# A change to a kernel

A Trainium2 kernel in raw Bass. Each change is traced through the code before it is run; then its result is given, and at the end why.

## The inputs

From the reference program:

~~~python
kernel_name = 'mk_gps_d2_gnn_r8_07d691'
~~~

The reference program's inputs, by name, type and shape:

~~~text
x: float32 [2000, 256]
src: int32 [64000]
dst: int32 [64000]
edge_attr_128: float32 [64000, 128]
edge_attr_16: float32 [64000, 16]
edge_attr_4: float32 [64000, 4]
edge_weight: float32 [64000]
L0_gnn_w1: float32 [256, 64]
L0_gnn_b1: float32 [64]
L0_gnn_kw1: float32 [128, 32]
L0_gnn_kb1: float32 [32]
L0_gnn_kw2: float32 [32, 4160]
L0_gnn_kb2: float32 [4160]
L0_gnn_w2: float32 [64, 256]
L0_gnn_b2: float32 [256]
L0_gnn_g_in: float32 [256]
L0_gnn_be_in: float32 [256]
L0_gnn_m_in: float32 [256]
L0_gnn_v_in: float32 [256]
L0_gnn_g_msg: float32 [64]
L0_gnn_be_msg: float32 [64]
L0_gnn_m_msg: float32 [64]
L0_gnn_v_msg: float32 [64]
L0_gnn_g_upd: float32 [64]
L0_gnn_be_upd: float32 [64]
L0_gnn_m_upd: float32 [64]
L0_gnn_v_upd: float32 [64]
L0_gnn_g_out: float32 [256]
L0_gnn_be_out: float32 [256]
L0_gnn_m_out: float32 [256]
L0_gnn_v_out: float32 [256]
L0_mix_w_qkv: float32 [256, 768]
L0_mix_b_qkv: float32 [768]
L0_mix_kln_g: float32 [32]
L0_mix_kln_b: float32 [32]
L0_mix_vln_g: float32 [32]
L0_mix_vln_b: float32 [32]
L0_mix_w1: float32 [256, 256]
L0_mix_b1: float32 [256]
L0_mix_w2: float32 [256, 256]
L0_mix_b2: float32 [256]
L0_ffn_weight: float32 [256, 256]
L0_ffn_bias: float32 [256]
L1_gnn_W_up0: float32 [64, 64]
L1_gnn_W_up1: float32 [64, 64]
L1_gnn_M1: float32 [16, 64]
L1_gnn_M2: float32 [64, 64]
L1_gnn_M3: float32 [64, 64]
L1_gnn_M4: float32 [64, 256]
L1_gnn_W_lin0: float32 [64, 64]
L1_gnn_W_lin1: float32 [64, 64]
L1_gnn_Wsc0: float32 [64, 64]
L1_gnn_Wsc1: float32 [64, 64]
L1_gnn_Wc0: float32 [64, 5]
L1_gnn_Wc1: float32 [64, 4]
L1_gnn_WB0: float32 [64, 64]
L1_gnn_WB1: float32 [64, 64]
L1_gnn_gamma0: float32 [64]
L1_gnn_beta0: float32 [64]
L1_gnn_gamma1: float32 [64]
L1_mix_Wqkv: float32 [1536, 256]
L1_mix_Wout: float32 [256, 512]
L1_mix_bout: float32 [256]
L1_ffn_attention_mask: float32 [8, 1, 1, 512]
L1_ffn_wr: float32 [256, 1]
L1_ffn_br: float32 [1]
L1_ffn_w1: float32 [256, 1024]
L1_ffn_b1: float32 [1024]
L1_ffn_w2: float32 [1024, 256]
L1_ffn_b2: float32 [256]
~~~

## The kernel

This version passes the check below. Parts that the changes do not touch are left out, as marked.

~~~python
from contextlib import ExitStack
import concourse.bass as bass
from concourse import mybir
F32 = mybir.dt.float32
I32 = mybir.dt.int32
F32R = mybir.dt.float32r
BF16 = mybir.dt.bfloat16
ALU = mybir.AluOpType
ACT = mybir.ActivationFunctionType
AX = mybir.AxisListType
P = 128
N, D, E = 2000, 256, 64000
NT = (N + P - 1) // P
NPAD = NT * P
LAST = N - (NT - 1) * P
ET = E // P
WIN = 8
NW = N + WIN
H = 64
KH = 32
GR = 5
QT = ET // 4
QB = 5
NB = QT // QB
XT_ = QT + 2
CH = H + 1 + KH
MIX0 = 4
LEAD = 8
AAT = MIX0 + 4 * NT + 6
H1AT = [AAT + 4 + 2 * i for i in range(8)]
MOAT = [H1AT[-1] + 2 + 3 * i for i in range(8)]
ETP = 512
ROUND = 24
ROUNDS = -(-ET // ROUND)
QR = ROUND // 4
NQ = ROUNDS * QR
NO = NQ // 2
MLPS = 3 * NO + 4
RBS = ROUNDS + 1
OCT = 8 * P
NSLOT = 3
NCH = 500
EPS = 1e-5
SMALL = 1720
NA = 5
ARENA = 32256
RING = 7744
SEL = N // 2 - 1
class Area:
    def __init__(self, tensor, start, end):
        self.tensor, self.at, self.end = tensor, start, end
    def take(self, n):
        a = self.at
        self.at += n
        assert self.at <= self.end, (self.at, self.end)
        return self.tensor[:, a:a + n]
def build(nc, A, out):
    ctx = ExitStack()
    with ctx:
        def sb(name, cols, dt=F32, parts=P):
            return ctx.enter_context(nc.sbuf_tensor(name, [parts, cols], dt))
        def sem(name):
            return ctx.enter_context(nc.semaphore(name))
        arena = sb("arena", ARENA)
        ring = sb("ring", RING)
        XT = sb("XT", 2 * NPAD)[:, :].rearrange("p (k n) -> p k n", k=2)
# ... lines 67 to 69 left out
        LO = sb("LO", ET)
# ... lines 71 to 75 left out
        npassI = sb("npassI", 2, I32, 1)
        W2S = sb("W2S", 16 * H)[:, :].rearrange("p (q j) -> p q j", q=16)
        wfT = sb("wfT", 512)[:, :].rearrange("p (k c) -> p k c", k=2)
        ps = ctx.enter_context(nc.psum_tensor("ps", [P, 8, 512], F32))
        sm = Area(small, 0, SMALL)
        ident = sm.take(P)
# ... lines 82 to 87 left out
        bnv = sm.take(30).rearrange("p (v c) -> p v c", v=5)
        bns = sm.take(6)
        bnb = sm.take(6)
        bnt = sm.take(6)
        ones = sm.take(P)
        w1g = sm.take(2 * H).rearrange("p (k h) -> p k h", k=2)
# ... lines 94 to 118 left out
        def rows(off):
            return arena[:, off:off + NT * D].rearrange("p (t d) -> p t d", d=D)
        def cols(off, k=2):
            return arena[:, off:off + k * NPAD].rearrange("p (k n) -> p k n", k=k)
        YT = cols(0)
        ROW = rows(4096)
        YROW = rows(8192)
        LT = cols(12288)
        H1T = LT
        MO = cols(4096)
        MT = arena[0:H, 16384:16384 + NPAD]
        EA = arena[:, 8192:9728].rearrange("p (g e) -> p g e", g=3)
        KC = arena[:, 9728:11264].rearrange("p (b g c) -> p b g c", b=3, c=32)
        SQ = arena[:, 11264:11776]
        RT = arena[:, 11776:12032].rearrange("p (g e) -> p g e", g=2)
        AF = arena[:, 12032:12032 + 2 * CH].rearrange("p (g c) -> p g c", g=2)
        OU = arena[:, 18432:23552].rearrange("p (b q e) -> p b q e", b=2, q=16)
        RM = arena[:, 23552:25600].rearrange("p (b t q w) -> p b t q w", b=2, t=4, q=KH)
        MROW = arena[:, 26624:26624 + NT * H].rearrange("p (t h) -> p t h", h=H)
# ... lines 138 to 144 left out
        VS = a1.take(NT * 16)
        r0 = Area(ring, 0, RING)
        MR = r0.take(4 * 4 * CH).rearrange("p (g t c) -> p g t c", g=4, t=4)
        SW = r0.take(2 * 20 * 32).rearrange("p (b t w) -> p b t w", b=2, t=20)
        AFT = r0.take(2 * 160).rearrange("p (b e) -> p b e", b=2)
        UB = r0.take(2 * 160).rearrange("p (b e) -> p b e", b=2)
        U = arena[:, 18432:18432 + NPAD]
# ... lines 152 to 154 left out
        KVM = r0.take(2 * P).rearrange("p (g c) -> p g c", g=2)
        AM = r0.take(512).rearrange("p (g c) -> p g c", g=2)
        GM = r0.take(512).rearrange("p (g c) -> p g c", g=2)
# ... lines 158 to 161 left out
        span = sm.take(2)
# ... lines 163 to 171 left out
        UPR = rows(26752)
# ... lines 173 to 184 left out
        Q = a3.take(2 * 4 * 8 * H).rearrange("p (g s c) -> p g s c", g=2, s=4)
        EV = a3.take(2 * 9 * H).rearrange("p (g b c) -> p g b c", g=2, c=H)
        SS = a3.take(3 * 8 * 32).rearrange("p (o s k w) -> p o s k w", o=3, s=8, k=4)
        OH = a3.take(8 * WIN).rearrange("p (s w) -> p s w", s=8)
# ... lines 189 to 192 left out
        RBF = a3b.take(3 * OCT // 2).rearrange("p (g e) -> p g e", g=3)
        r3 = Area(ring, 0, 2432)
        shv = r3.take(ETP * 4).rearrange("p (t k) -> p t k", k=4)
        AR = arena[:, 18432:22528].rearrange("p (t b c) -> p t b c", b=4, c=64)
        BR = arena[:, 26752:30848].rearrange("p (t b c) -> p t b c", b=4, c=64)
        TMP = [arena[:, 22528 + 512 * i:23040 + 512 * i].rearrange("p (t c) -> p t c", c=64) for i in range(4)]
        BT = cols(12320)
        Y1 = cols(8192)
        OT = cols(18432)
        HT = cols(12320, 8)
        WB = arena[:, 28704:28704 + NPAD]
# ... lines 204 to 211 left out
        fb2 = r4.take(256)
        fw1 = ring[:, 0:2048].rearrange("p (k c) -> p k c", k=2)
        fw2 = r4.take(2048).rearrange("p (m c) -> p m c", m=8)
        OUTR = XT.rearrange("p k n -> p (k n)").rearrange("p (t d) -> p t d", d=D)
        junk = XT[:, 0, 0:N]
        mtab = nc.dram_tensor("mtab", [NPAD, H], F32, kind="Internal").ap()
        utab = nc.dram_tensor("utab", [NPAD, D], F32, kind="Internal").ap()
        lod = nc.dram_tensor("lod", [ET], F32, kind="Internal").ap()
        S = {n: sem(n) for n in (
            "s_zero", "s_idx", "s_const", "s_x", "s_w0", "s_lod", "s_lo", "s_npass", "s_dve", "s_span",
            "s_bnvar", "s_bnstd", "s_bn", "s_lt", "s_msg", "s_mt", "s_mtr", "s_mrow", "s_mtab",
            "s_wc", "s_kv", "s_kvc", "s_mx", "s_vstd", "s_kvt", "s_kvm", "s_A", "s_Am",
            "s_G", "s_Gm", "s_bv", "s_bvm", "s_h1", "s_h1e", "s_mm", "s_moe", "s_mo",
            "s_e", "s_relu", "s_tr", "s_rc", "s_mask", "s_seg", "s_oc", "s_aff", "s_ae", "s_con", "s_conc",
            "s_rmw", "s_step", "s_base",
            "s_u", "s_ue", "s_o0", "s_w1", "s_ff", "s_up", "s_upr", "s_utab", "s_w4", "s_fw1",
            "s_k1", "s_k1q", "s_v1", "s_v1q", "s_v1s", "s_v1std", "s_rk1", "s_v1n", "s_kvt1", "s_vnf",
            "s_kvm1", "s_A1", "s_Am1", "s_G1", "s_Gm1",
            "s_y1", "s_y1e", "s_acc1", "s_mlp", "s_silu", "s_tpw", "s_prod", "s_seg1", "s_ev", "s_turn", "s_rmw1", "s_oh",
            "s_ar", "s_are", "s_b", "s_bt", "s_bte", "s_o", "s_oe", "s_nr", "s_nre", "s_nvar", "s_nstd",
            "s_wb", "s_wbe", "s_wct", "s_wcol", "s_hh", "s_he", "s_yy", "s_out", "s_store", "s_base1")}
        lnr = [[sem(f"{w}{n}") for n in range(4)] for w in ("rowT", "row", "lnvar", "lnstd", "lny", "colT", "col", "xt")]
        rowT, row, lnvar, lnstd, lny, colT, col, xtd = lnr
        gath = [sem(f"gath{k}") for k in range(4)]
        eal = [sem(f"eal{k}") for k in range(3)]
        rbl = [sem(f"rbl{k}") for k in range(3)]
        g1l = [sem(f"g1l{k}") for k in range(NSLOT)]
        block = ctx.enter_context(nc.Block())
        NLOAD = {}
        def fills(n, of, slots):
            return len(range(n % slots, of, slots))
        turned = ps[:, 5, 0:32 * NA]
        pick = ident.rearrange("p (t k w) -> p k t w", t=4, k=4)
        def sums(t):
            return turned.rearrange("p (h w) -> p h w", h=NA)[:, :, WIN * t:WIN * t + WIN]
        def half_of(c):
            return slice(c % 2 * H, (c % 2 + 1) * H)
        def vload(eng):
            eng.wait_ge(S["s_npass"], 1)
            return eng.value_load(npassI[0:1, 0:1], min_val=1, max_val=N // WIN + 1)
        @block.sync
        def _(sp):
            def ld(dst, a, s):
                NLOAD[s] = NLOAD.get(s, 0) + 1
                return sp.dma_start(dst, a).then_inc(S[s], 16)
            ld(drI, A["dst_r"], "s_idx")
            ld(dstI, A["dst_l"], "s_idx")
            sp.wait_ge(S["s_zero"], 2)
            ld(ROW[:, 0:NT - 1, :], A["x"][0:(NT - 1) * P, :].rearrange("(t p) d -> p t d", p=P), "s_x")
            ld(ROW[0:LAST, NT - 1, :], A["x"][(NT - 1) * P:N, :], "s_x")
            ld(ident, A["ident"], "s_const")
            ld(iota8, A["iota8"], "s_const")
            ld(bnv.rearrange("p v c -> p (v c)"), A["bnv"], "s_const")
            ld(ones, A["ones"], "s_const")
            ld(src[:, :], A["src_l"], "s_const")
            ld(ewt[:, :], A["ew"], "s_const")
            ld(mask32, A["mask32"], "s_const")
            ld(w1g.rearrange("p k h -> p (k h)"), A["w1g"], "s_const")
            for d_, n_ in ((kw1, "kw1"), (kb1c, "kb1c"), (idd, "idd"), (w2g, "w2g"), (wV[0:CH, :], "wV"),
                           (bq, "bq"), (b1c, "b1c"), (b2c, "b2c"), (bfc, "bfc"), (boc, "boc"),
                           (l1v.rearrange("p v c -> p (v c)"), "l1v"), (brc, "brc"), (fb1, "fb1"), (wr, "wr"),
                           (bkvr, "bkvr"), (gkv, "gkv"), (bkv, "bkv"),
# ... lines 274 to 278 left out
            for k in range(2):
                ld(XT[:, k, 0:N], A["xT"][k * P:(k + 1) * P, :], "s_w0")
            sp.wait_ge(S["s_span"], 1)
            sp.dma_start(lod.rearrange("(p q) -> p q", q=4), lohi[0:125, 0:4]).then_inc(S["s_lod"], 16)
            sp.wait_ge(S["s_lod"], 16)
            sp.dma_start(LO[:, :], lod.rearrange("(a n) -> a n", a=1).broadcast_to([P, ET])).then_inc(S["s_lo"], 16)
            sp.wait_ge(S["s_mrow"], 2)
            sp.dma_start(mtab.rearrange("(t p) h -> p t h", p=P), MROW).then_inc(S["s_mtab"], 16)
            npass = vload(sp)
            sp.wait_ge(colT[0], 8)
            with sp.Fori(0, npass) as j:
                for n in range(QT):
                    sp.wait_ge(S["s_e"], j * QT + max(n - 3, -1) + 2)
                    sp.dma_start(EA[:, n % 3, :], A["eaT"][:, n * 512:(n + 1) * 512]).then_inc(eal[n % 3], 16)
                for k in range(3):
# ... lines 294 to 330 left out
        def _(pool):
            npass = vload(pool)
            pool.wait_ge(S["s_mtab"], 16)
            with pool.Fori(0, npass) as j:
                for n in range(QT):
                    pool.wait_ge(S["s_seg"], j * QT + max(n - 4, -1) + 2)
                    pool.sem_inc(S["s_step"], 1)
                    for k in range(4):
# ... lines 339 to 354 left out
        def _(act):
            def rows_and_std(v):
                if v:
                    for i in range(NT // 2):
                        act.wait_ge(rowT[v], i + 1)
                        act.activation(ROW[:, 2 * i:2 * i + 2, :].rearrange("p t d -> p (t d)"),
                                       ps[:, 4 + i % 4, :], ACT.Copy).then_inc(row[v], 1)
                act.wait_ge(lnvar[v], 1)
                act.activation(std, var, ACT.Sqrt).then_inc(lnstd[v], 1)
            def cols_out(v):
                for i in range(NT // 2):
                    c, k = divmod(i, 2)
                    act.wait_ge(colT[v], i + 1)
                    act.activation(YT[:, k, 512 * c:512 * c + 512], ps[:, i % 4, :], ACT.Copy).then_inc(col[v], 1)
            act.wait_ge(S["s_bnvar"], 1)
            act.activation(bns, bnt, ACT.Sqrt).then_inc(S["s_bnstd"], 1)
            rows_and_std(0)
            cols_out(0)
            act.wait_ge(col[0], 8)
            act.wait_ge(S["s_bn"], 1)
            for k in range(2):
                act.activation(LT[:, k, :], YT[:, k, :], ACT.Relu, bias=bnb[:, k:k + 1],
                               scale=bns[:, k:k + 1]).then_inc(S["s_lt"], 1)
            for c in range(4):
                act.wait_ge(S["s_msg"], c + 1)
                act.activation(MT[:, 512 * c:512 * c + 512], ps[0:H, c, :], ACT.Relu, bias=bnb[0:H, 2:3],
                               scale=bns[0:H, 2:3]).then_inc(S["s_mt"], 1)
            act.sem_inc(S["s_relu"], 1)
            act.sem_inc(S["s_rc"], 1)
            act.sem_inc(S["s_oc"], 1)
            act.sem_inc(S["s_ae"], 1)
            act.sem_inc(S["s_conc"], 1)
            act.wait_ge(S["s_w0"], 16 * NLOAD["s_w0"])
            npass = vload(act)
            def relu(j, n):
                act.wait_ge(S["s_e"], j * QT + n + 2)
                act.wait_ge(S["s_tr"], j * QT + max(n - 2, -1) + 2)
                act.activation(RT[:, n % 2, :], ps[:, 0, 0:P], ACT.Relu, bias=kb1c[:, 0:1]).then_inc(S["s_relu"], 1)
            def edges(j, n):
                act.wait_ge(S["s_tr"], j * QT + n + 2)
                act.wait_ge(S["s_seg"], j * QT + max(n - 4, -1) + 2)
                act.activation(MR[:, n % 4, :, H + 1:], ps[:, 1, 0:P].rearrange("p (t q) -> p t q", t=4),
                               ACT.Copy).then_inc(S["s_rc"], 1)
            def affine(j, n):
                act.wait_ge(S["s_aff"], j * XT_ + n + 2)
                ins = None
                if n < QT:
                    ins = act.activation(AF[:, n % 2, :], ps[:, 4, 0:CH], ACT.Copy)
                if n >= 2:
                    b, k = divmod(n - 2, QB)
                    if k == 0:
                        act.wait_ge(S["s_con"], j * NB + max(b - 2, -1) + 2)
                    ins = act.activation(AFT[0:CH, b % 2, 32 * k:32 * k + 32].rearrange("p (t w) -> p t w", t=4),
                                         ps[0:CH, 4, P:2 * P].rearrange("p (t w) -> p t w", t=4)[:, :, 0:WIN], ACT.Copy)
                ins.then_inc(S["s_ae"], 1)
            def outer(j, n):
                b, k = divmod(n, QB)
                act.wait_ge(S["s_seg"], j * QT + n + 2)
                if k == 0:
                    act.wait_ge(S["s_con"], j * NB + max(b - 2, -1) + 2)
                act.activation(OU[:, b % 2, :, 32 * k:32 * k + 32].rearrange("p q (t w) -> p q t w", t=4),
                               ps[:, 2 + n % 2, :].rearrange("p (t q w) -> p q t w", t=4, q=16),
                               ACT.Copy).then_inc(S["s_oc"], 1)
            def contracted(j, b):
                act.wait_ge(S["s_con"], j * NB + b + 2)
                act.wait_ge(S["s_rmw"], (j * NB + max(b - 2, -1) + 1) * 20 + 1)
                act.activation(UB[:, b % 2, :], ps[:, 5, 0:160], ACT.Copy).then_inc(S["s_conc"], 1)
            def mix(j, n):
                t, k = divmod(n - MIX0, 4)
# ... lines 424 to 434 left out
                if n in H1AT:
# ... lines 436 to 440 left out
                    act.activation(H1T[:, o, 512 * c:512 * c + 512], ps[:, 6 + i % 2, :], ACT.Gelu,
                                   bias=bvec[:, o:o + 1]).then_inc(S["s_h1e"], 1)
                if n in MOAT:
                    i = MOAT.index(n)
                    c, o = divmod(i, 2)
                    act.wait_ge(S["s_mm"], j * 8 + i + 1)
                    act.activation(MO[:, o, 512 * c:512 * c + 512], ps[:, 6 + i % 2, :], ACT.Identity,
                                   bias=b2c[:, o:o + 1]).then_inc(S["s_moe"], 1)
            with act.Fori(0, npass) as j:
                for n in range(-3, QT + 7):
# ... lines 451 to 473 left out
            def silu(j, o, layer_):
                act.wait_ge(S["s_mlp"], j * MLPS + 3 * o + layer_ + 10)
                act.activation((R1, R2, R3)[layer_].rearrange("p (b e) -> p b e", b=2), ps[:, 0:2, 0:256],
                               ACT.Silu).then_inc(S["s_silu"], 1)
            def collect(j, n, par):
                act.wait_ge(S["s_seg1"], j * NQ + n + 3)
                act.wait_ge(S["s_turn"], j * (NQ + 1) + n + 1)
                sg = ps[:, 4, :].rearrange("p (b c) -> p b c", c=H)
                act.activation(EV[:, par, 0:4, :], sg[:, 0:4, :], ACT.Copy)
                act.activation(EV[:, par, 4:9:2, :], sg[:, 5:8, :], ACT.Copy)
                act.activation(EV[:, par, 5:8:2, :], sg[:, 4:5, :].broadcast_to([P, 2, H]), ACT.Copy).then_inc(S["s_ev"], 1)
            def squares(u):
                for h in range(8):
                    q = act.activation(SQ1[:, 64 * h:64 * h + 64], ps[:, 6, 64 * h:64 * h + 64], ACT.Square,
                                       accum_out=VS1[:, u, h:h + 1])
                return q
# ... lines 490 to 534 left out
            for i in range(NT // 2):
                act.wait_ge(S["s_ar"], i + 1)
                act.activation(AR[:, 2 * i:2 * i + 2, :, :].rearrange("p t b c -> p (t b c)"), ps[:, 4 + i % 4, :],
                               ACT.Copy).then_inc(S["s_are"], 1)
            def back(i):
                c, k = divmod(i, 2)
                act.wait_ge(S["s_bt"], i + 1)
                act.activation(BT[:, k, 512 * c:512 * c + 512], ps[:, i % 4, :], ACT.Copy).then_inc(S["s_bte"], 1)
            for i in range(4):
                back(i)
            for i in range(8):
                c, o = divmod(i, 2)
                act.wait_ge(S["s_y1"], i + 1)
                act.activation(Y1[:, o, 512 * c:512 * c + 512], ps[:, 4 + i % 4, :], ACT.Identity,
                               bias=boc[:, o:o + 1]).then_inc(S["s_y1e"], 1)
            for i in range(4, 8):
                back(i)
            for i in range(8):
                c, k = divmod(i, 2)
                act.wait_ge(S["s_o"], i + 1)
                act.activation(OT[:, k, 512 * c:512 * c + 512], ps[:, 4 + i % 4, :], ACT.Copy).then_inc(S["s_oe"], 1)
            act.wait_ge(S["s_nvar"], 1)
            act.activation(nrm, nrm, ACT.Sqrt).then_inc(S["s_nstd"], 1)
            rows_and_std(3)
            cols_out(3)
            for c in range(4):
                act.wait_ge(S["s_wb"], c + 1)
                act.activation(WB[:, 512 * c:512 * c + 512], ps[:, 4 + c, :], ACT.Identity,
                               bias=brc[:, 0:1]).then_inc(S["s_wbe"], 1)
            for i in range(32):
                c, m = divmod(i, 8)
                act.wait_ge(S["s_hh"], i + 1)
                act.activation(HT[:, m, 512 * c:512 * c + 512], ps[:, i % 4, :], ACT.Gelu_apprx_tanh,
                               bias=fb1[:, m:m + 1]).then_inc(S["s_he"], 1)
        @block.tensor
        def _(pe):
            def to_rows(v):
                pe.wait_ge(xtd[v], 1)
                for i in range(NT // 2):
                    if v == 3:
                        pe.wait_ge(xtd[v], i // 2 + 1)
                    if i >= 4:
                        pe.wait_ge(row[v], i - 3)
                    for t in range(2):
                        for k in range(2):
                            tr = pe.transpose(ps[:, 4 + i % 4, t * D + k * P:t * D + (k + 1) * P],
                                              XT[:, k, (2 * i + t) * P:(2 * i + t + 1) * P], ident)
                    tr.then_inc(rowT[v], 1)
            def to_cols(v):
                for i in range(NT // 2):
                    c, k = divmod(i, 2)
                    pe.wait_ge(lny[v], 4 * c + 4)
                    if i >= 4:
                        pe.wait_ge(col[v], i - 3)
                    for t in range(4):
                        tr = pe.transpose(ps[:, i % 4, t * P:(t + 1) * P], YROW[:, 4 * c + t, k * P:(k + 1) * P], ident)
                    tr.then_inc(colT[v], 1)
            pe.wait_ge(S["s_const"], 16 * NLOAD["s_const"])
            pe.wait_ge(S["s_idx"], 32)
            pe.wait_ge(S["s_span"], 1)
            pe.transpose(ps[0:1, 7, 0:125], span[0:125, 0:1], ident[0:125, 0:125]).then_inc(S["s_span"], 1)
            to_cols(0)
            for c in range(4):
                pe.wait_ge(S["s_lt"], 2)
                for k in range(2):
                    mm = pe.matmul(ps[0:H, c, :], w1g[:, k, :], LT[:, k, 512 * c:512 * c + 512],
                                   start=(k == 0), stop=(k == 1))
                mm.then_inc(S["s_msg"], 1)
            for i in range(2):
                pe.wait_ge(S["s_mt"], 2 * i + 2)
                for t in range(8):
                    n = 8 * i + t
                    tr = pe.transpose(ps[:, 4 + i, t * H:(t + 1) * H], MT[:, n * P:(n + 1) * P], ident[0:H, 0:H])
                tr.then_inc(S["s_mtr"], 1)
            pe.wait_ge(S["s_w0"], 16 * NLOAD["s_w0"])
            pe.wait_ge(S["s_mrow"], 2)
            pe.sem_inc(S["s_e"], 1)
            pe.sem_inc(S["s_tr"], 1)
            pe.sem_inc(S["s_seg"], 1)
            pe.sem_inc(S["s_aff"], 1)
            pe.sem_inc(S["s_con"], 1)
            npass = vload(pe)
            def edge_net(j, n):
                pe.wait_ge(eal[n % 3], (j * fills(n, QT, 3) + n // 3 + 1) * 16)
                pe.wait_ge(S["s_relu"], j * QT + n + 1)
                for t in range(4):
                    mm = pe.matmul(ps[32 * t:32 * t + 32, 0, 0:P], kw1, EA[:, n % 3, t * P:(t + 1) * P],
                                   start=True, stop=True)
                mm.then_inc(S["s_e"], 1)
            def edge_rows(j, n):
                pe.wait_ge(S["s_relu"], j * QT + n + 2)
                pe.wait_ge(S["s_rc"], j * QT + n + 1)
                pe.wait_ge(S["s_mask"], j * QT + n + 1)
                pe.transpose(ps[:, 1, 0:P], RT[:, n % 2, :], ident).then_inc(S["s_tr"], 1)
            def affine(j, n, part):
                if part == 0:
                    pe.wait_ge(S["s_ae"], j * XT_ + n + 1)
                    if n >= 2:
                        tr = pe.transpose(ps[0:CH, 4, P:2 * P], AF[:, n % 2, :], ident)
                        if n >= QT:
                            tr.then_inc(S["s_aff"], 1)
                elif n < QT:
                    pe.wait_ge(S["s_mask"], j * QT + n + 2)
# ... lines 638 to 642 left out
            def outer(j, n):
                pe.wait_ge(S["s_oc"], j * QT + max(n - 2, -1) + 2)
                for t in range(4):
                    for h in range(2):
                        mm = pe.matmul(ps[h * H:(h + 1) * H, 2 + n % 2, t * P:(t + 1) * P], MR[:, n % 4, t, 0:H],
                                       RM[:, n % 2, t, 16 * h:16 * h + 16, :].rearrange("p q w -> p (q w)"),
                                       start=True, stop=True)
                mm.then_inc(S["s_seg"], 1)
            def contract(j, b, part):
                if part == 0:
                    pe.wait_ge(S["s_oc"], j * QT + b * QB + QB + 1)
                    pe.wait_ge(S["s_ae"], j * XT_ + b * QB + QB + 3)
                    pe.wait_ge(S["s_conc"], j * NB + b + 1)
                    pe.matmul(ps[0:H, 5, 0:160], wV[0:CH, :], AFT[0:CH, b % 2, :], start=True, stop=False)
                for q in range(16)[(0, 6, 12)[part]:(6, 12, 16)[part]]:
                    mm = pe.matmul(ps[q % 2 * H:(q % 2 + 1) * H, 5, 0:160], W2S[:, q, :], OU[:, b % 2, q, :],
                                   start=(q == 1), stop=(q >= 14))
                if part == 2:
                    mm.then_inc(S["s_con"], 1)
# ... lines 662 to 796 left out
            def weights(j, n, quad, octet):
                pe.wait_ge(S["s_prod"], j * NQ + n + 3)
                if octet is not None:
                    pe.wait_ge(S["s_silu"], j * MLPS + 3 * octet + 3)
                for a in range(2):
                    c = (2 * quad + a) * P
                    for h in range(2):
                        hs = slice(h * H, (h + 1) * H)
                        mm = pe.matmul(ps[:, 2 + h, a * D:(a + 1) * D], R3[hs, c:c + P], m4[hs, :], start=True, stop=True)
                mm.then_inc(S["s_tpw"], 1)
            def segment(j, n, par, slot):
                pe.wait_ge(S["s_prod"], j * NQ + n + 4)
                pe.wait_ge(S["s_ev"], j * NQ + n + 2)
                for t in range(4):
                    mm = pe.matmul(ps[32 * t:32 * t + 32, 4, :],
                                   SS[:, slot // 2, slot % 2 * 4 + t, :, :].rearrange("p k w -> p (k w)"),
                                   Q[:, par, t, :], start=True, stop=True)
                mm.then_inc(S["s_seg1"], 1)
            def turn(j, n, par):
                pe.wait_ge(S["s_ev"], j * NQ + n + 3)
                pe.wait_ge(S["s_rmw1"], j * 4 * (NQ + 2) + 4 * (n + 2) + 1)
                for m, (b, k) in enumerate(((7, 3), (5, 2), (4, 1), (0, 0), (2, 0))):
                    tr = pe.matmul(turned[:, 32 * m:32 * m + 32], EV[:, par, b:b + 2, :].rearrange("p b c -> p (b c)"),
                                   pick[:, k, :, :], start=True, stop=True)
                tr.then_inc(S["s_turn"], 1)
# ... lines 822 to 887 left out
            def back(i):
                c, k = divmod(i, 2)
                pe.wait_ge(S["s_b"], c // 2 + 1)
                if i >= 4:
                    pe.wait_ge(S["s_bte"], i - 3)
                for t in range(4):
                    tr = pe.transpose(ps[:, i % 4, t * P:(t + 1) * P],
                                      BR[:, 4 * c + t, 2 * k:2 * k + 2, :].rearrange("p b c -> p (b c)"), ident)
                tr.then_inc(S["s_bt"], 1)
# ... lines 897 to 899 left out
            for i in range(8):
                c, o = divmod(i, 2)
                pe.wait_ge(S["s_are"], i + 5) if i < 4 else pe.wait_ge(S["s_y1e"], i - 3)
                for k in range(2):
                    mm = pe.matmul(ps[:, 4 + i % 4, :], GM1[:, k, o * P:(o + 1) * P], YT[:, k, 512 * c:512 * c + 512],
# ... lines 905 to 908 left out
            for i in range(8):
                c, k = divmod(i, 2)
                pe.wait_ge(S["s_bte"], i + 1)
                pe.wait_ge(S["s_oe"], i - 3) if i >= 4 else pe.wait_ge(S["s_y1e"], i + 5)
                pe.matmul(ps[:, 4 + i % 4, :], bdb[:, k, :], BT[:, k, 512 * c:512 * c + 512], start=True, stop=False)
                pe.matmul(ps[:, 4 + i % 4, :], bds[:, k, :], YT[:, k, 512 * c:512 * c + 512], start=False,
# ... lines 915 to 921 left out
            to_cols(3)
            pe.wait_ge(row[3], 8)
            pe.wait_ge(S["s_fw1"], 16)
            for c in range(4):
                pe.wait_ge(col[3], 2 * c + 2)
                for k in range(2):
                    mm = pe.matmul(ps[:, 4 + c, :], wrb[:, k, :], YT[:, k, 512 * c:512 * c + 512],
                                   start=(k == 0), stop=(k == 1))
                mm.then_inc(S["s_wb"], 1)
            for i in range(4):
                pe.wait_ge(S["s_wbe"], 4)
                for t in range(4):
                    tr = pe.transpose(ps[:, 4 + i, t * P:(t + 1) * P], WB[:, (4 * i + t) * P:(4 * i + t + 1) * P], ident)
                tr.then_inc(S["s_wct"], 1)
            for i in range(32):
                c, m = divmod(i, 8)
# ... lines 938 to 953 left out
        def _(dve):
            links = [0]
            def link(ins):
                links[0] += 1
                ins.then_inc(S["s_dve"], 1)
                dve.wait_ge(S["s_dve"], links[0])
            def layer_norm(v):
                for t in range(NT):
                    if v:
                        dve.wait_ge(row[v], t // 2 + 1)
                    ins = dve.bn_stats(st[:, t, :], ROW[:, t, :])
                link(ins)
                for t in range(NT):
                    ins = dve.bn_aggr(mv[:, t, :], st[:, t, :])
                link(ins)
                dve.tensor_scalar(var, mv[:, :, 1], EPS, None, ALU.add).then_inc(lnvar[v], 1)
                dve.wait_ge(lnstd[v], 1)
                link(dve.reciprocal(rs, std))
                for t in range(NT):
                    dve.tensor_scalar(YROW[:, t, :], ROW[:, t, :], mv[:, t, 0:1], rs[:, t:t + 1],
                                      ALU.subtract, ALU.mult).then_inc(lny[v], 1)
            dve.memset(ROW[:, NT - 1, :], 0.0).then_inc(S["s_zero"], 1)
            dve.memset(XT[:, :, N:NPAD], 0.0).then_inc(S["s_zero"], 1)
            dve.memset(vacc[:, :], 0.0)
            dve.memset(dloc[:, ET:], -1.0)
            dve.memset(baseI[:, :], 0)
            dve.wait_ge(S["s_idx"], 32)
            dve.tensor_copy(dstF[:, :], dstI)
            link(dve.tensor_copy(dr, drI))
            dve.memset(MR[:, :, :, H:H + 1], 1.0)
            dve.memset(SW, 0.0)
            drv = dr.rearrange("p (q e) -> p q e", q=4)
            dve.tensor_reduce(lohi[0:125, 0:4], drv, AX.X, ALU.min)
            link(dve.tensor_reduce(lohi[0:125, 4:8], drv, AX.X, ALU.max))
            link(dve.tensor_tensor(cnt3[0:125, 0, 0:4], lohi[0:125, 4:8], lohi[0:125, 0:4], ALU.subtract))
            dve.tensor_reduce(span[0:125, 0:1], cnt3[0:125, 0, 0:4], AX.X, ALU.max).then_inc(S["s_span"], 1)
            dve.wait_ge(S["s_span"], 2)
            link(dve.tensor_reduce(span[0:1, 1:2], ps[0:1, 7, 0:125], AX.X, ALU.max))
            link(dve.tensor_copy(npassI[0:1, 1:2], span[0:1, 1:2]))
            link(dve.tensor_scalar(npassI[0:1, 1:2], npassI[0:1, 1:2], 3, None, ALU.arith_shift_right))
            dve.tensor_scalar(npassI[0:1, 0:1], npassI[0:1, 1:2], 1, None, ALU.add).then_inc(S["s_npass"], 1)
            dve.wait_ge(S["s_const"], 16 * NLOAD["s_const"])
            dve.tensor_scalar(bnt, bnv[:, 3, :], EPS, None, ALU.add).then_inc(S["s_bnvar"], 1)
            dve.wait_ge(S["s_bnstd"], 1)
            link(dve.reciprocal(bns, bns))
            link(dve.tensor_tensor(bns, bns, bnv[:, 0, :], ALU.mult))
            link(dve.tensor_tensor(bnb, bnv[:, 4, :], bnv[:, 2, :], ALU.subtract))
            link(dve.tensor_tensor(bnb, bnb, bns, ALU.mult))
            dve.tensor_tensor(bnb, bnb, bnv[:, 1, :], ALU.add).then_inc(S["s_bn"], 1)
            dve.wait_ge(S["s_x"], 32)
            layer_norm(0)
            for i in range(2):
                dve.wait_ge(S["s_mtr"], i + 1)
                dve.tensor_copy(MROW[:, 8 * i:8 * i + 8, :].rearrange("p t h -> p (t h)"),
                                ps[:, 4 + i, :]).then_inc(S["s_mrow"], 1)
            def centre(w, g, c):
                wv = w.rearrange("p (g c) -> p g c", c=c)
                m = wmean[0:w.shape[0], 0:g]
                link(dve.tensor_reduce(m, wv, AX.X, ALU.add))
                link(dve.tensor_scalar(m, m, 1.0 / c, None, ALU.mult))
                link(dve.tensor_tensor(wv, wv, m.unsqueeze(2).broadcast_to([w.shape[0], g, c]), ALU.subtract))
            dve.wait_ge(S["s_w0"], 16 * NLOAD["s_w0"])
            for k in range(2):
                centre(wkv[:, k, :], 16, 32)
# ... lines 1018 to 1020 left out
            for k in range(2):
                link(dve.scalar_tensor_tensor(XT[:, k, :], YT[:, k, :], bnb[:, 4 + k:5 + k], XT[:, k, :], ALU.add, ALU.add))
            dve.wait_ge(S["s_lo"], 16)
            link(dve.tensor_copy(base[:, :], LO[:, :]))
            npass = vload(dve)
            regs = [dve.alloc_register(name=f"start{k}") for k in range(GR)]
            def window_starts(t, n):
                dve.load(regs[0:n], baseI[0:1, bass.ds(LEAD + t, n)])
                return [dve.snap(x, min_val=0, max_val=N) for x in regs[0:n]]
            def windows(done):
                dve.tensor_tensor(dloc[:, 0:ET], dstF[:, :], base[:, :], ALU.subtract)
                dve.tensor_copy(baseI[:, LEAD:LEAD + ET], base[0:1, :]).then_inc(S["s_oh"], 1)
                dve.wait_ge(S["s_oh"], done)
            def next_windows(done):
                dve.tensor_scalar(base[:, :], base[:, :], float(WIN), float(N), ALU.add,
                                  ALU.min).then_inc(S["s_oh"], 1)
                dve.wait_ge(S["s_oh"], done)
            dve.sem_inc(S["s_rmw"], 1)
            dve.sem_inc(S["s_mask"], 1)
            with dve.Fori(0, npass) as j:
                per = 2 + 2 * NB
                windows(j * per + 1)
                def select(b):
                    c = j * per + 1 + 2 * b
                    o = SW[:, b % 2, :, 0:WIN]
                    dve.tensor_tensor(o, iota8.unsqueeze(1).broadcast_to([P, 20, WIN]),
                                      dloc[:, 20 * b:20 * b + 20].unsqueeze(2).broadcast_to([P, 20, WIN]),
                                      ALU.is_equal).then_inc(S["s_oh"], 1)
                    dve.wait_ge(S["s_oh"], c + 1)
                    dve.tensor_tensor(o, o, ewt[:, 20 * b:20 * b + 20].unsqueeze(2).broadcast_to([P, 20, WIN]),
                                      ALU.mult).then_inc(S["s_oh"], 1)
                    dve.wait_ge(S["s_oh"], c + 2)
                def masks(n):
                    b, k = divmod(n, QB)
                    dve.wait_ge(S["s_rc"], j * QT + n + 2)
                    dve.wait_ge(S["s_seg"], j * QT + max(n - 2, -1) + 2)
                    dve.tensor_tensor(RM[:, n % 2, :, :, :],
                                      ps[:, 1, 0:P].rearrange("p (t q) -> p t q", t=4).unsqueeze(3).broadcast_to([P, 4, KH, WIN]),
                                      SW[:, b % 2, 4 * k:4 * k + 4, 0:WIN].unsqueeze(2).broadcast_to([P, 4, KH, WIN]),
                                      ALU.mult).then_inc(S["s_mask"], 1)
                def add(b, k, first):
                    if k == 0:
                        dve.wait_ge(S["s_conc"], j * NB + b + 2)
                    v = vacc[:, bass.ds(first[k % 4], WIN)]
                    dve.wait_ge(S["s_rmw"], (j * NB + b) * 20 + k + 1)
                    dve.tensor_tensor(v, v, UB[:, b % 2, WIN * k:WIN * k + WIN], ALU.add).then_inc(S["s_rmw"], 1)
                def mix(n):
# ... lines 1068 to 1072 left out
                    if 0 <= t < NT and k == 1:
                        dve.wait_ge(S["s_kvc"], j * NT + t + 1)
                        dve.tensor_reduce(vs, SQ.rearrange("p (g c) -> p g c", c=32), AX.X, ALU.add).then_inc(S["s_mx"], 1)
                        dve.wait_ge(S["s_mx"], c + 1)
                        dve.tensor_scalar(vs, vs, 1.0 / 32, EPS, ALU.mult, ALU.add).then_inc(S["s_mx"], 1)
# ... lines 1078 to 1151 left out
                def select(t0, o, slot, step):
                    c = b0 + j * per + 1 + 2 * o
                    if step == 0:
                        dve.tensor_tensor(OH, iota8.unsqueeze(1).broadcast_to([P, 8, WIN]),
                                          dloc[:, bass.ds(t0, 8)].unsqueeze(2).broadcast_to([P, 8, WIN]),
                                          ALU.is_equal).then_inc(S["s_oh"], 1)
                    else:
                        dve.wait_ge(S["s_oh"], c + 1)
                        dve.tensor_tensor(SS[:, slot, :, :, :], OH.unsqueeze(2).broadcast_to([P, 8, 4, WIN]),
                                          shv[:, bass.ds(t0, 8), :].unsqueeze(3).broadcast_to([P, 8, 4, WIN]),
                                          ALU.mult).then_inc(S["s_oh"], 1)
                def add1(n, t, first):
                    if t == 0:
                        dve.wait_ge(S["s_turn"], j * (NQ + 1) + n + 3)
                    a = acc1[:, :, bass.ds(first[t], WIN)]
                    dve.wait_ge(S["s_rmw1"], j * 4 * (NQ + 2) + 4 * (n + 2) + t + 1)
                    dve.tensor_tensor(a, a, sums(t), ALU.add).then_inc(S["s_rmw1"], 1)
                def products(par, slot, part):
                    tp = ps[:, 2:4, :].rearrange("p h (a b c) -> p (h a) b c", a=2, b=4)
                    x = G1[:, slot, :, :].rearrange("p s (b c) -> p s b c", b=4)
                    q = Q[:, par, :, :].rearrange("p s (b c) -> p s b c", b=8)
                    if part == 0:
                        return dve.tensor_tensor(q[:, :, 0:5:4, :], tp[:, :, 0:2, :],
                                                 x[:, :, 0:1, :].broadcast_to([P, 4, 2, H]), ALU.mult)
                    return dve.tensor_tensor(q[:, :, 4 * part - 3:4 * part, :],
                                             tp[:, :, part + 1:part + 2, :].broadcast_to([P, 4, 3, H]), x[:, :, 1:4, :],
                                             ALU.mult)
# ... lines 1179 to 1217 left out
            def W(v):
                return wc[:, v, :].unsqueeze(1).broadcast_to([P, NT // 2, 64])
            def tt(o, a, b, op):
                link(dve.tensor_tensor(o, a, b, op))
            for h in range(2):
                A_ = AR[:, h * NT // 2:(h + 1) * NT // 2, :, :]
                B_ = BR[:, h * NT // 2:(h + 1) * NT // 2, :, :]
# ... lines 1225 to 1313 left out
def kernel(**inputs):
# ... lines 1315 to 1317 left out
    I = {k: np.asarray(v) for k, v in inputs.items()}
    perm = np.concatenate([np.arange(64)] + [64 + 3 * np.arange(64) + x for x in range(3)])
    def kt(a):
        k = a.shape[0] // 128
        return np.ascontiguousarray(a.reshape(k, 128, -1).transpose(1, 0, 2).reshape(128, -1))
    def colv(v):
        return np.ascontiguousarray(v.reshape(-1, 128).T)
    def twice(v):
        return np.concatenate([v, v])
    def blocks(parts):
        a = np.zeros((128, 2, 128), np.float32)
        for n, b in enumerate(parts):
            r = 64 * (n % 2)
            a[r:r + 64, n // 2, r:r + 64] = b
        return a.reshape(128, 256)
    A = {}
# ... lines 1334 to 1347 left out
    A["iota8"] = np.tile(np.arange(WIN, dtype=np.float32), (128, 1))
# ... lines 1349 to 1370 left out
    A["kb1c"] = np.tile(g("kb1"), 4)[:, None]
    A["idd"] = np.tile(np.eye(H, dtype=np.float32), (2, 1))
    A["w2g"] = np.tile(g("w2")[:, perm], (2, 1))
# ... lines 1374 to 1384 left out
    A["gkv"] = np.tile(np.concatenate([np.tile(m("kln_g"), 8), np.tile(m("vln_g"), 8)]), (128, 1))
    A["bkv"] = np.tile(np.concatenate([np.tile(m("kln_b"), 8), np.tile(m("vln_b"), 8)]), (128, 1))
# ... lines 1387 to 1397 left out
    def two(w):
        a = np.zeros((128, 128), np.float32)
        a[:w.shape[0], :64] = w
        a[64:64 + w.shape[0], :64] = w
        return a
    A["m1"], A["m2"], A["m3"] = two(g1("M1")), two(g1("M2")), two(g1("M3"))
    A["m4"] = np.tile(g1("M4"), (2, 1))
# ... lines 1405 to 1411 left out
    A["wc"] = np.tile(np.concatenate([g1("Wc0").T.reshape(-1), g1("Wc1").T.reshape(-1)]), (128, 1))
# ... lines 1413 to 1423 left out
    A["brc"] = np.tile(f("br"), (128, 1))
# ... lines 1425 to 1427 left out
    A["fb2"] = np.tile(f("b2")[perm], (128, 1))
    nc = _bacc.Bacc("TRN2", target_bir_lowering=False, num_devices=1)
    arrays, aps = {}, {}
    for name, a in A.items():
# ... lines 1432 to 1434 left out
        aps[name] = nc.dram_tensor("in_" + name, a.shape, mybir.dt.from_np(a.dtype), kind="ExternalInput").ap()
    out = nc.dram_tensor("out_0", (N, D), F32, kind="ExternalOutput").ap()
# ... lines 1437 to 1442 left out
~~~

## The check

Each version is built for the chip and then run in the instruction-level simulator with its race detector on. The run must end, and the outputs must be finite and agree with the reference within bounds. A version can fail by a data race, a semaphore race, a deadlock, NaN or inf, wrong values, a read of memory that it has not written, or a refusal by the build. The simulator fills memory that was never written with NaN and refuses most reads of bytes that still belong to an earlier tile. The race detector takes semaphore waits and drains, with what follows from them, as order. Queue order serves between TensorE's matmuls and transposes, except in the row-tile case below; on another engine it does not order a compute instruction's write after an earlier compute instruction's read, whatever the distance. It also counts as data races, when nothing orders them, two engines on one PSUM bank and 32-partition quadrant, reads included; two matmuls from different row tiles of one tiling mode into one bank and quadrant; and two Pool instructions in which different Q7 cores both read or both write the same 16 partitions, the cores being counted from each operand's start partition. A wait on an engine's compute instruction covers its earlier compute instructions. Most reads of SBUF or PSUM bytes last written under another tensor's name are refused, padding included.

## Change 1, to the kernel above

~~~diff
--- before.py
+++ after.py
@@ -218,7 +218,7 @@
         utab = nc.dram_tensor("utab", [NPAD, D], F32, kind="Internal").ap()
         lod = nc.dram_tensor("lod", [ET], F32, kind="Internal").ap()
         S = {n: sem(n) for n in (
-            "s_zero", "s_idx", "s_const", "s_x", "s_w0", "s_lod", "s_lo", "s_npass", "s_dve", "s_span",
+            "s_zero", "s_idx", "s_bnl", "s_const", "s_x", "s_w0", "s_lod", "s_lo", "s_npass", "s_dve", "s_span",
             "s_bnvar", "s_bnstd", "s_bn", "s_lt", "s_msg", "s_mt", "s_mtr", "s_mrow", "s_mtab",
             "s_wc", "s_kv", "s_kvc", "s_mx", "s_vstd", "s_kvt", "s_kvm", "s_A", "s_Am",
             "s_G", "s_Gm", "s_bv", "s_bvm", "s_h1", "s_h1e", "s_mm", "s_moe", "s_mo",
@@ -256,12 +256,15 @@
                 return sp.dma_start(dst, a).then_inc(S[s], 16)
             ld(drI, A["dst_r"], "s_idx")
             ld(dstI, A["dst_l"], "s_idx")
-            sp.wait_ge(S["s_zero"], 2)
-            ld(ROW[:, 0:NT - 1, :], A["x"][0:(NT - 1) * P, :].rearrange("(t p) d -> p t d", p=P), "s_x")
+            sp.wait_ge(S["s_zero"], 1)
+            for c in range(4):
+                t = min(4 * c + 4, NT - 1)
+                ld(ROW[:, 4 * c:t, :], A["x"][512 * c:t * P, :].rearrange("(t p) d -> p t d", p=P), "s_x")
             ld(ROW[0:LAST, NT - 1, :], A["x"][(NT - 1) * P:N, :], "s_x")
+            ld(bnv.rearrange("p v c -> p (v c)"), A["bnv"], "s_bnl")
             ld(ident, A["ident"], "s_const")
             ld(iota8, A["iota8"], "s_const")
-            ld(bnv.rearrange("p v c -> p (v c)"), A["bnv"], "s_const")
+            sp.wait_ge(S["s_zero"], 2)
             ld(ones, A["ones"], "s_const")
             ld(src[:, :], A["src_l"], "s_const")
             ld(ewt[:, :], A["ew"], "s_const")
@@ -369,16 +372,22 @@
             act.wait_ge(S["s_bnvar"], 1)
             act.activation(bns, bnt, ACT.Sqrt).then_inc(S["s_bnstd"], 1)
             rows_and_std(0)
-            cols_out(0)
-            act.wait_ge(col[0], 8)
             act.wait_ge(S["s_bn"], 1)
-            for k in range(2):
-                act.activation(LT[:, k, :], YT[:, k, :], ACT.Relu, bias=bnb[:, k:k + 1],
-                               scale=bns[:, k:k + 1]).then_inc(S["s_lt"], 1)
+            def message(c):
+                act.wait_ge(S["s_msg"], c + 1)
+                act.activation(MT[:, 512 * c:512 * c + 512], ps[0:H, 4 + c, :], ACT.Relu, bias=bnb[0:H, 2:3],
+                               scale=bns[0:H, 2:3]).then_inc(S["s_mt"], 1)
             for c in range(4):
-                act.wait_ge(S["s_msg"], c + 1)
-                act.activation(MT[:, 512 * c:512 * c + 512], ps[0:H, c, :], ACT.Relu, bias=bnb[0:H, 2:3],
-                               scale=bns[0:H, 2:3]).then_inc(S["s_mt"], 1)
+                for k in range(2):
+                    act.wait_ge(colT[0], 2 * c + k + 1)
+                    act.activation(YT[:, k, 512 * c:512 * c + 512], ps[:, 2 * c % 4 + k, :], ACT.Copy).then_inc(col[0], 1)
+                for k in range(2):
+                    act.wait_ge(col[0], 2 * c + k + 1)
+                    act.activation(LT[:, k, 512 * c:512 * c + 512], YT[:, k, 512 * c:512 * c + 512], ACT.Relu,
+                                   bias=bnb[:, k:k + 1], scale=bns[:, k:k + 1]).then_inc(S["s_lt"], 1)
+                if c:
+                    message(c - 1)
+            message(3)
             act.sem_inc(S["s_relu"], 1)
             act.sem_inc(S["s_rc"], 1)
             act.sem_inc(S["s_oc"], 1)
@@ -593,18 +602,29 @@
             pe.wait_ge(S["s_idx"], 32)
             pe.wait_ge(S["s_span"], 1)
             pe.transpose(ps[0:1, 7, 0:125], span[0:125, 0:1], ident[0:125, 0:125]).then_inc(S["s_span"], 1)
-            to_cols(0)
-            for c in range(4):
-                pe.wait_ge(S["s_lt"], 2)
+            def message(c):
+                pe.wait_ge(S["s_lt"], 2 * c + 2)
                 for k in range(2):
-                    mm = pe.matmul(ps[0:H, c, :], w1g[:, k, :], LT[:, k, 512 * c:512 * c + 512],
+                    mm = pe.matmul(ps[0:H, 4 + c, :], w1g[:, k, :], LT[:, k, 512 * c:512 * c + 512],
                                    start=(k == 0), stop=(k == 1))
                 mm.then_inc(S["s_msg"], 1)
+            for c in range(4):
+                for k in range(2):
+                    pe.wait_ge(lny[0], 4 * c + 4)
+                    if c >= 2:
+                        pe.wait_ge(col[0], 2 * c + k - 3)
+                    for t in range(4):
+                        tr = pe.transpose(ps[:, 2 * c % 4 + k, t * P:(t + 1) * P], YROW[:, 4 * c + t, k * P:(k + 1) * P],
+                                          ident)
+                    tr.then_inc(colT[0], 1)
+                if c:
+                    message(c - 1)
+            message(3)
             for i in range(2):
                 pe.wait_ge(S["s_mt"], 2 * i + 2)
                 for t in range(8):
                     n = 8 * i + t
-                    tr = pe.transpose(ps[:, 4 + i, t * H:(t + 1) * H], MT[:, n * P:(n + 1) * P], ident[0:H, 0:H])
+                    tr = pe.transpose(ps[:, i, t * H:(t + 1) * H], MT[:, n * P:(n + 1) * P], ident[0:H, 0:H])
                 tr.then_inc(S["s_mtr"], 1)
             pe.wait_ge(S["s_w0"], 16 * NLOAD["s_w0"])
             pe.wait_ge(S["s_mrow"], 2)
@@ -961,6 +981,8 @@
                 for t in range(NT):
                     if v:
                         dve.wait_ge(row[v], t // 2 + 1)
+                    elif t % 4 == 0:
+                        dve.wait_ge(S["s_x"], 16 * (t // 4 + 1) if t < 12 else 80)
                     ins = dve.bn_stats(st[:, t, :], ROW[:, t, :])
                 link(ins)
                 for t in range(NT):
@@ -987,12 +1009,7 @@
             link(dve.tensor_reduce(lohi[0:125, 4:8], drv, AX.X, ALU.max))
             link(dve.tensor_tensor(cnt3[0:125, 0, 0:4], lohi[0:125, 4:8], lohi[0:125, 0:4], ALU.subtract))
             dve.tensor_reduce(span[0:125, 0:1], cnt3[0:125, 0, 0:4], AX.X, ALU.max).then_inc(S["s_span"], 1)
-            dve.wait_ge(S["s_span"], 2)
-            link(dve.tensor_reduce(span[0:1, 1:2], ps[0:1, 7, 0:125], AX.X, ALU.max))
-            link(dve.tensor_copy(npassI[0:1, 1:2], span[0:1, 1:2]))
-            link(dve.tensor_scalar(npassI[0:1, 1:2], npassI[0:1, 1:2], 3, None, ALU.arith_shift_right))
-            dve.tensor_scalar(npassI[0:1, 0:1], npassI[0:1, 1:2], 1, None, ALU.add).then_inc(S["s_npass"], 1)
-            dve.wait_ge(S["s_const"], 16 * NLOAD["s_const"])
+            dve.wait_ge(S["s_bnl"], 16)
             dve.tensor_scalar(bnt, bnv[:, 3, :], EPS, None, ALU.add).then_inc(S["s_bnvar"], 1)
             dve.wait_ge(S["s_bnstd"], 1)
             link(dve.reciprocal(bns, bns))
@@ -1000,12 +1017,16 @@
             link(dve.tensor_tensor(bnb, bnv[:, 4, :], bnv[:, 2, :], ALU.subtract))
             link(dve.tensor_tensor(bnb, bnb, bns, ALU.mult))
             dve.tensor_tensor(bnb, bnb, bnv[:, 1, :], ALU.add).then_inc(S["s_bn"], 1)
-            dve.wait_ge(S["s_x"], 32)
             layer_norm(0)
+            dve.wait_ge(S["s_span"], 2)
+            link(dve.tensor_reduce(span[0:1, 1:2], ps[0:1, 7, 0:125], AX.X, ALU.max))
+            link(dve.tensor_copy(npassI[0:1, 1:2], span[0:1, 1:2]))
+            link(dve.tensor_scalar(npassI[0:1, 1:2], npassI[0:1, 1:2], 3, None, ALU.arith_shift_right))
+            dve.tensor_scalar(npassI[0:1, 0:1], npassI[0:1, 1:2], 1, None, ALU.add).then_inc(S["s_npass"], 1)
             for i in range(2):
                 dve.wait_ge(S["s_mtr"], i + 1)
                 dve.tensor_copy(MROW[:, 8 * i:8 * i + 8, :].rearrange("p t h -> p (t h)"),
-                                ps[:, 4 + i, :]).then_inc(S["s_mrow"], 1)
+                                ps[:, i, :]).then_inc(S["s_mrow"], 1)
             def centre(w, g, c):
                 wv = w.rearrange("p (g c) -> p g c", c=c)
                 m = wmean[0:w.shape[0], 0:g]
~~~

### Trace

1. Hunks in order.
- Semaphore list: adds `s_bnl`.
- Sync: `s_zero` is waited at 1, then at 2 later. The `x` load becomes four chunk loads plus the tail, all on `s_x`. `bnv` moves to `s_bnl`.
- ACT: `cols_out(0)` is replaced by a per-chunk loop over `YT`, `LT`, `MT`; `message(c)` reads bank `4 + c`.
- PE: chunk loop, transposes into banks `2 * c % 4 + k`, message matmuls into banks 4 to 7, `MT` transposes into banks 0 and 1.
- DVE `layer_norm`: `s_x` waits at 16, 32, 48, 80.
- DVE prologue: the `npass` block moves after `layer_norm(0)`; the waits on `s_const` and on `s_x` at 32 go; `s_bnl` at 16 comes in.
- DVE `MROW` copy: reads banks 0 and 1.

2. `s_zero`. DVE writes `ROW[:, NT - 1, :]` with the first increment, then `XT[:, :, N:NPAD]` with the second. Both come from one in-order engine, so value 1 means that the `ROW` memset is done. The chunk loads cover tiles 0-3, 4-7, 8-11 and 12-14, since `t = min(16, 15)`. Row ranges are 0:512, 512:1024, 1024:1536 and 1536:1920. The tail fills `ROW[0:80, 15]`, with LAST = 2000 - 1920 = 80. Only the tail meets the memset, and it follows the wait at 1. The `XT` loads on `s_w0` follow the wait at 2. This closes.

3. `s_bnl`. `ld` counts one load, 16 in all, and DVE waits for 16. That full count covers `bnv`. `s_const` loses one load and `NLOAD["s_const"]` drops with it. This closes.

4. Removed `s_const` wait on DVE. Do the later reads of `iota8` and `ewt` still have an order? PE runs `pe.wait_ge(S["s_const"], 16 * NLOAD["s_const"])` before the transpose that raises `s_span` to 2, and DVE keeps `dve.wait_ge(S["s_span"], 2)` ahead of the `npass` block and hence of `select`. The order carries over through PE. The reads of `bnv` rest on `s_bnl`. Closed by the `s_span` wait.

5. `s_x` at intermediate values. The increments are five DMAs issued back to back by SP, each `.then_inc(S["s_x"], 16)`, with no wait on `s_x` between them. DVE runs `dve.wait_ge(S["s_x"], 16 * (t // 4 + 1) if t < 12 else 80)`. At t = 0 the value is 16, at t = 4 it is 32, at t = 8 it is 48, at t = 12 it is 80.
Can 16 be made of increments other than the first load's? The Trainium skill's DMA page says that a DMA's 16 comes from engines that finish independently, and that with two DMAs in flight on one semaphore a wait for 16 times a count can pass before the earlier one has landed. It also says completion is not FIFO per issuing engine. The second chunk's early +1 writes can therefore fill the 16 while part of tiles 0-3 is still missing. The read `bn_stats(st[:, 0, :], ROW[:, 0, :])` is of bytes that the wait at 16, taken alone, does not order after the load.
The old code waited only for the whole total, 32 of two loads. The wait at 80 is the total and is sound; the waits at 16, 32 and 48, taken alone, are not. Taken alone, each can be met by different increments. Other streams in the kernel use one semaphore per slot: `eal[n % 3]`, `rbl`, `g1l`.

6. ACT and PE chunk loop, banks 0-3. At c = 0, k = 0 and 1 use banks 0 and 1; c = 1 uses 2 and 3; c = 2 returns to 0 and 1; c = 3 to 2 and 3. PE at c = 2, k = 0 waits `col[0]` at 2 * 2 + 0 - 3 = 1, the copy of bank 0. At c = 3, k = 1 it waits for 4, the copy of bank 3. ACT waits `colT[0]` at 2c + k + 1, from 1 to 8. These agree.
`LT` chunk c waits `col[0]` at 2c + k + 1, which covers its own `YT` write. `message(c)` on PE waits `s_lt` at 2c + 2, both halves of the chunk. ACT `message(c - 1)` comes after the `YT` copies of chunk c, and PE issues `message(c - 1)` after chunk c's transposes. For c = 2 PE needs `col[0]` at 1 and 2, which ACT gives in its c = 0 trip. No cycle appears.

7. `MT` transposes in banks 0 and 1. PE waits `s_mt` at 2 and 4. For i = 0, bank 0 was last read by the `YT` copy of chunk 2, and ACT's `message(1)`, which raises `s_mt` to 2, comes after that copy. For i = 1, `s_mt` at 4 is after every ACT read of bank 1. DVE reads banks 0 and 1 after `s_mtr`. This closes.

8. Bank 7. The span transpose writes `ps[0:1, 7, 0:125]`. DVE now reads it after `layer_norm(0)`: `dve.tensor_reduce(span[0:1, 1:2], ps[0:1, 7, 0:125], AX.X, ALU.max)`. PE `message(3)` now writes `ps[0:H, 4 + c, :]` = bank 7, partitions 0-63, quadrant 0 included.
What holds PE back? It waits `s_lt` at 8, which follows ACT's chunk 3 copies, the transposes of chunk 3 and `lny[0]` at 16. `lny` reaches 16 at DVE's last `YROW` write, ahead of the reduce in the DVE queue. No wait by PE or ACT before `message(3)` is on anything that DVE raises after the reduce. PE waits for `s_mrow`, but only later. In the old code the messages used banks 0-3 and the reduce came before the layer norm. So this read and this write are unordered: a data race on bank 7, quadrant 0. The likely timing puts the reduce first, but nothing orders it.

9. Step 8's neighbours: messages 0 to 2 use banks 4, 5 and 6, which have no earlier user here. `npass` is read by other engines through `s_npass`, later but still raised, and no printed wait on it lies ahead of the layer norm on PE or ACT. SP waits `s_mrow` before `vload`, after the block. No deadlock shows.

10. Weighing. Two points stand: the partial waits on `s_x`, unsound taken alone (step 5), and the unordered bank 7 pair (step 8). The second is missing order on every schedule. The first is met at t = 0 of `layer_norm(0)`, before any message matmul, while the second comes at the end of the prologue. The forecast is a semaphore race on `s_x`, with the bank 7 data race as the next candidate.

Verdict before the run: it fails with a semaphore race (chance of passing: 4 in 100).

### Result

The version failed with a data race.

~~~text
PsumBankConflict: PSUM bank conflict (core 0): PE WRITE(ps) and the earlier DVE READ(ps) both use PSUM bank 7, partitions 0-31, and nothing orders them: the earlier instruction is DVE instruction #70 and engine PE is only synchronized with DVE instructions through #69.
Prior Instruction I-21184 : DVE TensorReduce wait:S[s_span]>=2 out=[dt.float32@small_set+1243:[[1720, 1], [1, 1]]] in=[dt.float32@ps_set+3584:[[4096, 1], [1, 125]]] op=AluOpType.max axis=AxisListType.X  update:S[s_dve]++1
Current Instruction I-10110 :  PE Matmult wait:S[s_lt]>=8 out=[dt.float32@ps_set+3584:[[4096, 64], [1, 512]]] in=[dt.float32@arena_set+13824:[[32256, 128], [1, 512]], dt.float32@small_set+488:[[1720, 128], [1, 64]]] start_tensor_calc=True stop_tensor_calc=False tile_size=(128, 64) tile_position=(0, 0) 
~~~

## Trying a fix

Step 8 found this. DVE #70 is the moved `tensor_reduce` on bank 7; PE's `s_lt` >= 8 matmul is `message(3)`, ordered only through #69. PE needs a wait raised after the reduce, and `s_npass` is one. Step 5's partial `s_x` waits are guarded on SP too.

~~~diff
--- before.py
+++ after.py
@@ -260,4 +260,6 @@
             for c in range(4):
                 t = min(4 * c + 4, NT - 1)
+                if c:
+                    sp.wait_ge(S["s_x"], 16 * c)
                 ld(ROW[:, 4 * c:t, :], A["x"][512 * c:t * P, :].rearrange("(t p) d -> p t d", p=P), "s_x")
             ld(ROW[0:LAST, NT - 1, :], A["x"][(NT - 1) * P:N, :], "s_x")
@@ -620,4 +622,5 @@
                 if c:
                     message(c - 1)
+            pe.wait_ge(S["s_npass"], 1)
             message(3)
             for i in range(2):
~~~

`s_npass` rises after the reduce in DVE's queue, so bank 7 is ordered. No cycle forms: the `npass` block needs `s_span` at 2, which PE raised earlier, and DVE's `s_mtr` wait comes later. SP now issues each later chunk only after the previous one has landed, so 16, 32 and 48 have one meaning each; 80 is the total. No semaphore is added. The remaining risk is a hidden fault in the moved banks. Chance of passing: 88 in 100.

The patched version passed the check.

The run confirms that the wait on `s_npass` closes the reported pair; the patched version was not run on a chip. That wait is a cure. The `s_x` waits on SP were not tested alone, and the failing run had passed the partial waits without a report, so the pass does not show that they mend anything. They give up the overlap of the first four chunk loads and hold back the loads queued behind them. A semaphore per chunk would keep it, if enough are free.

## Why change 1 failed

The rule that decides the case is in the check's text and rests on the Trainium skill's PSUM page: two engines on one bank and quadrant need an order, reads included. On a chip an overlap raises `PSUM_COLLISION`, and a late reduce would read overwritten data.

In the first kernel the reduce stood before `layer_norm(0)` and the messages used banks 0 to 3. PE's `lny[0]` waits therefore covered the reduce.

The trace in hindsight. Step 8 found a real lack of order and named the reported pair. Step 10 ranked steps 5 and 8 wrongly: it expected a semaphore race on `s_x` first. The run passed those waits and stopped at the bank conflict. Why the checker raised nothing there is not shown by the message.

Step 5's reading of change 1 rests on the Trainium skill's DMA page: taken alone, a wait at 16, 32 or 48 with several DMAs in flight on one semaphore can be met before the earlier chunk has landed. In the patched version SP waits for 16, 32 and 48 before it issues the next chunk. An increment that DVE's wait for 16, 32 or 48 does not count then comes from a DMA issued after the counted increments have arrived, so it is ordered after them.

The lack of order on bank 7 could be read from the printed code; the check's text spells out the rule for that pair.

To carry over. When a PSUM access is moved in its engine's queue or to another bank, look for every access by another engine to the same bank and quadrant, reads included. The later access of each pair must be ordered, directly or through other waits, after something raised by the earlier one, or by a compute instruction or a drain after it on its engine. Waiting on the read's predecessor, here the last `lny[0]`, is not enough.
